# A change to a kernel

A Trainium2 kernel in raw Bass for eight cores. Each change is traced through the code before it is run; then its result is given, and at the end why.

## The inputs

From the reference program:

~~~python
kernel_name = 'mk_vit_tower_cls_d1_tok_img512_d41d87'
~~~

The reference program's inputs, by name, type and shape, before any split over the cores:

~~~text
x: float32 [16, 32, 32, 29]
cls_tok: float32 [1, 1, 512]
L0_tok_W: float32 [29, 512]
L0_attn_log_lambda: float32 [128]
L0_attn_B: float32 [128, 512]
L0_attn_C: float32 [512, 128]
L0_attn_log_dt: float32 []
L0_ffn_Wa: float32 [3, 160, 160]
L0_ffn_ba: float32 [3, 160]
L0_ffn_Ws: float32 [3, 160, 160]
L0_ffn_bs: float32 [3, 160]
~~~

## The kernel

This version passes the check below. Parts that the changes do not touch are left out, as marked.

~~~python
import math
from contextlib import ExitStack
import numpy as np
import concourse.bass as bass
from concourse import mybir
F32 = mybir.dt.float32
F32R = mybir.dt.float32r
BF16 = mybir.dt.bfloat16
I32 = mybir.dt.int32
ALU = mybir.AluOpType
ACT = mybir.ActivationFunctionType
AX = mybir.AxisListType
P = 128
# ... lines 14 to 18 left out
BLK = 32
NB = P // BLK
# ... lines 21 to 33 left out
GE = P + BLK
# ... lines 35 to 38 left out
F_MAIN, F_MAIN_REM, F_REM_MAIN, F_REM, F_W3, F_B3, F_END = np.cumsum([0, 2 * P, 2 * BLK, 2 * P, P, 3 * BLK, 1]).tolist()
# ... lines 40 to 59 left out
def after(eng, sem, count):
    if count > 0:
        eng.wait_ge(sem, count)
def vit_layer(nc, x_rep, x_nat, bw, lam, consts, peT_in, pe, wc, cls, ffn, wf, out):
    BATCH, D = out.shape[0], out.shape[2]
    TOK = out.shape[1] - 1
    NS = P
    F = x_nat.shape[1]
    GT = GROUP
    TPG = GT // P
    TILES = TOK // P
    G = BATCH * TOK // GT
# ... lines 72 to 78 stand in the diff
    def tile0(g):
        return TPG * ((g - 1) // BATCH)
    def h_index(g, c):
        return c if g == 1 else 1 + TPG * (g - 1) + c
    def pass_of(g):
        return [g in groups for groups in PASS].index(True) + 1
    def whole(p):
        return slice(h_index(PASS[p - 1][0], 0), h_index(PASS[p - 1][-1], tiles(PASS[p - 1][-1]) - 1) + 1)
# ... lines 87 to 101 left out
    ctx = ExitStack()
    with ctx:
        def sb(name, shape, dt=F32):
            return ctx.enter_context(nc.sbuf_tensor(name, shape, dt))
        def sem(name):
            return ctx.enter_context(nc.semaphore(name))
        BW = sb("BW", [P, DC, RG])
        W4T = sb("W4T", [P, DC, NB, BLK])
        lam_sb = sb("lam_sb", [P, 2 + NS + TILES])
        t_col = lam_sb[:, 2 + NS:]
        log_decay = sb("log_decay", [P, 2 + NS])
# ... lines 113 to 120 left out
        mean_ones = sb("mean_ones", [P, P])
        ones_row = sb("ones_row", [P, MOST])
        peT = sb("peT", [P, TILES, DC, P])
        pe_sb = sb("pe_sb", [P, TILES, D])
        BW2 = sb("BW2", [P, DC, RG])
        pe_u = sb("pe_u", [P, TILES, RG])
        wc_sb = sb("wc_sb", [P, 2 * D])
        W4, CT = wc_sb[:, 0:D], wc_sb[:, D:2 * D]
# ... lines 129 to 134 stand in the diff
        weight = sb("weight", [P, TILES, NS])
        cls_sb = sb("cls_sb", [P, D + DC])
        cls_st, cls_mv, cls_ve, cls_sd = (sb(n, [P, w]) for n, w in (("cls_st", 6), ("cls_mv", 2), ("cls_ve", 1), ("cls_sd", 1)))
        root_of_one = sb("root_of_one", [P, 1])
        cls_r = sb("cls_r", [P, 4])
        clsT = sb("clsT", [P, DC])
        carry_cls = sb("carry_cls", [P, 1])
# ... lines 142 to 148 left out
        xr = sb("xr", [P, G, GT])
        xT = sb("xT", [P, G, GT], F32R)
# ... lines 151 to 154 left out
        rs1 = sb("rs1", [P, 4, TPG])
        state_in = sb("state_in", [P, 2, TPG, NS])
# ... lines 157 to 176 left out
        over_flag = sb("over_flag", [P, 1], I32)
        slot_more = sb("slot_more", [P, MOST])
        sel = sb("sel", [P, 2, MOST, SLOTS], F32R)
        selT = sb("selT", [SLOTS, MOST, P], BF16)
        featT = sb("featT", [P, SLOTS], F32R)
        hid1 = sb("hid1", [P, 5, SLOTS])
        w3_of = sb("w3_of", [SLOTS, 3, RW])
# ... lines 184 to 192 stand in the diff
        ps_sel = bank[7]
        ld_bw, ld_lam, ld_k, ld_wc, ld_cls, ld_ffn, ld_wf = (
            sem(n) for n in ("ld_bw", "ld_lam", "ld_k", "ld_wc", "ld_cls", "ld_ffn", "ld_wf"))
        ld_peT = [sem(f"ld_peT{n}") for n in range(TILES // 2)]
        ld_pe = [sem(f"ld_pe{n}") for n in range(TILES // 2)]
        ld_xr = [sem(f"ld_xr{n}") for n in range(3)]
        ld_xn = [sem(f"ld_xn{n}") for n in range(3)]
        ones_ready, w_mean_ready, w_mean_sum, w_centred, r_ready, r_part, r_split = (
            sem(n) for n in ("ones_ready", "w_mean_ready", "w_mean_sum", "w_centred", "r_ready", "r_part", "r_split"))
        lam_exp, ld_step, clip_done, decay_exp, weight_ready, t_ready, room_left = (
# ... lines 203 to 209 stand in the diff
            sem(n) for n in ("first_hi", "first_split", "x_hi", "x_split", "u_ready", "w_doubled"))
        var_made = sem("var_made")
        var_summed, var_shifted, ve1_ready, sd1_ready = (sem(n) for n in ("var_summed", "var_shifted", "ve1_ready", "sd1_ready"))
        root1 = [sem(f"root1_{n}") for n in range(4)]
        state_scaled, state_turned, stateT_ready = (sem(n) for n in ("state_scaled", "state_turned", "stateT_ready"))
        h_ready, h_added, h_centre, h_squared, ve2_ready, sd2_ready, scale_done, o_scaled = (
            sem(n) for n in ("h_ready", "h_added", "h_centre", "h_squared", "ve2_ready", "sd2_ready", "scale_done", "o_scaled"))
        root2 = [sem(f"root2_{n}") for n in range(5)]
        thr_ready, either_done, pre_done, row_capped, add_marked, masks_done, active_done, sum_done = (
            sem(n) for n in ("thr_ready", "either_done", "pre_done", "row_capped", "add_marked", "masks_done", "active_done", "sum_done"))
        hits_done, max_done, nib_done, op_step, op_done, op_hi, op_split, feat_done, rows_ready = (
            sem(n) for n in ("hits_done", "max_done", "nib_done", "op_step", "op_done", "op_hi", "op_split", "feat_done", "rows_ready"))
        slots_ready, slot_done, over_step, over_ready = (
            sem(n) for n in ("slots_ready", "slot_done", "over_step", "over_ready"))
        sel_ready, gather_ready, selT_ready, gather_copied, selT_copied = (
            sem(n) for n in ("sel_ready", "gather_ready", "selT_ready", "gather_copied", "selT_copied"))
        l1_ready, relu1, w3_ready, w3_copied, l2_ready = (
            sem(n) for n in ("l1_ready", "relu1", "w3_ready", "w3_copied", "l2_ready"))
        ffn_zeroed, b2_main, b2_ready = (sem(n) for n in ("ffn_zeroed", "b2_main", "b2_ready"))
        res_done, res_rounded, res_back, delta_ready, spread_ready, o_done = (
            sem(n) for n in ("res_done", "res_rounded", "res_back", "delta_ready", "spread_ready", "o_done"))
        o_stored, o_restored = sem("o_stored"), sem("o_restored")
        last_scaled, pads_zeroed = sem("last_scaled"), sem("pads_zeroed")
        block = ctx.enter_context(nc.Block())
        def ps_c(n):
            return bank[2 if n == MAIN else 6]
        def ps_hid(n):
            return bank[0 if n == MAIN else 5][:, 0:4 * SLOTS].rearrange("p (k n) -> p k n", k=4)
        def ps_h2(n):
            return bank[0 if n == MAIN else 5][0:SLOTS, 0:2 * RW].rearrange("p (q r) -> p q r", q=2)
        def ps_rest(n):
# ... lines 241 to 250 stand in the diff
            first = 1 + P * tile0(g)
            return out[(g - 1) % BATCH, first:first + GT, :].rearrange("(c p) d -> p c d", p=P)
        @block.sync
        def _(sp):
            def load_x(part, groups):
                a, b = groups
                sp.dma_start(xr[:, a:b, :], x_rep[:, a * GT:b * GT].rearrange("p (g n) -> p g n", n=GT)
                             ).then_inc(ld_xr[part], 16)
                sp.dma_start(x_in[:, a:b, :, :],
                             x_nat[a * GT:b * GT, :].rearrange("(g c p) f -> p g c f", p=P, c=TPG)).then_inc(ld_xn[part], 16)
            def load_peT(n):
                sp.dma_start(peT[:, 2 * n:2 * n + 2, :, :], peT_in[:, 2 * n:2 * n + 2, :, :]).then_inc(ld_peT[n], 16)
            def load_pe(n):
                sp.dma_start(pe_sb[:, 2 * n:2 * n + 2, :],
                             pe[2 * P * n:2 * P * (n + 1), :].rearrange("(c p) d -> p c d", p=P)).then_inc(ld_pe[n], 16)
            sp.dma_start(lam_sb[:, :], lam).then_inc(ld_lam, 16)
            sp.dma_start(BW[:, :, :], bw).then_inc(ld_bw, 16)
            load_peT(0)
            sp.dma_start(xr[:, 0, :], x_rep[:, 0:GT]).then_inc(ld_xr[0], 16)
# ... lines 270 to 279 stand in the diff
            load_peT(3)
            load_pe(2)
            load_pe(3)
            load_x(2, (2, G))
            def halves(a, b):
                return ffn[:, a:b].rearrange("p (m k) -> p m k", m=2)
            sp.dma_start(w2_of[:, :, 0:P], halves(F_MAIN, F_MAIN_REM)).then_inc(ld_ffn, 16)
            sp.dma_start(w2_of[:, :, P:GE], halves(F_MAIN_REM, F_REM_MAIN)).then_inc(ld_ffn, 16)
            sp.wait_ge(ffn_zeroed, 1)
            sp.dma_start(w2_low[:, :, 0:P], halves(F_REM_MAIN, F_REM)).then_inc(ld_ffn, 16)
            for k in range(4):
                r = slice(BLK * k, BLK * (k + 1))
                sp.dma_start(w2_low[r, k // 2, P:GE], ffn[r, F_REM + BLK * k:F_REM + BLK * (k + 1)]).then_inc(ld_ffn, 16)
            for m in range(2):
                row = slice(NFEAT * m + NFEAT - 1, NFEAT * (m + 1))
                for o, q in ((0, 0), (1, 1), (2, 1)):
                    main, low = F_W3 + BLK * q + 2 * o + m, F_W3 + 2 * BLK + 2 * o + m
                    r = slice(BLK * (2 * q + m), BLK * (2 * q + m + 1))
                    sp.dma_start(w3_rows[row, o, 0:P], ffn[:, main:main + 1].rearrange("p o -> o p"), allow_slow_non_contiguous=True
                                 ).then_inc(ld_ffn, 16)
                    sp.dma_start(w3_rows[row, o, P:GE], ffn[r, low:low + 1].rearrange("p o -> o p"), allow_slow_non_contiguous=True
                                 ).then_inc(ld_ffn, 16)
                sp.dma_start(w3_rows[row, :, GE:GE + 1], ffn[m:m + 5:2, F_B3:F_END].unsqueeze(0), allow_slow_non_contiguous=True).then_inc(ld_ffn, 16)
            def store(g, cols):
                sp.dma_start(rows_of(g)[:, :, cols], o_sb[:, h_index(g, 0):h_index(g, TPG), cols]).then_inc(o_stored, 16)
            for g in range(1, G):
                sp.wait_ge(o_scaled, g)
                store(g, slice(0, OUT_LO))
                store(g, slice(RES_END, D))
            sp.wait_ge(o_done, 1)
            sp.dma_start(out[:, 0, :], o_sb[0:BATCH, TPG, :]).then_inc(o_stored, 16)
            store(1, slice(OUT_LO, RES_END))
            store(2, slice(OUT_LO, RES_END))
            sp.wait_ge(o_scaled, G)
            sp.wait_ge(last_scaled, 1)
            store(G, slice(0, OUT_LO))
            store(G, slice(RES_END, D))
            sp.wait_ge(o_done, 2)
            store(3, slice(OUT_LO, RES_END))
            sp.wait_ge(o_done, MAIN)
            store(G, slice(OUT_LO, RES_END))
            sp.wait_ge(over_ready, 1)
            again = sp.value_load(over_flag[0:1, 0:1], min_val=0, max_val=1)
            sp.wait_ge(o_stored, 16 * STORES)
            with sp.If(again > 0):
                sp.wait_ge(o_done, PASSES)
                for g in range(1, G + 1):
                    sp.dma_start(rows_of(g)[:, :, OUT_LO:RES_END],
                                 o_sb[:, h_index(g, 0):h_index(g, TPG), OUT_LO:RES_END]).then_inc(o_restored, 16)
                sp.dma_start(out[:, 0, :], o_sb[0:BATCH, TPG, :]).then_inc(o_restored, 16)
                sp.wait_ge(o_restored, 16 * (G + 1))
            sp.nop()
        @block.gpsimd
        def _(pool):
            g_ = nc.gpsimd
            g_.iota(t_row[:, :], pattern=[[1, TOK]], base=0, channel_multiplier=0,
                    allow_small_or_imprecise_dtypes=True).then_inc(t_ready, 1)
            g_.memset(ones_bf[:, :], 1.0)
            pool.wait_ge(ld_bw, 16)
            g_.tensor_copy(BW2[:, :, 0:NS], BW[:, :, 0:NS])
            g_.tensor_scalar(BW2[:, :, NS:RG], BW[:, :, NS:RG], 2.0, None, ALU.mult).then_inc(w_doubled, 1)
            g_.memset(w2_low[:, :, P:GE], 0.0)
            g_.memset(w3_rows[:, :, :], 0.0).then_inc(ffn_zeroed, 1)
            g_.memset(feat_rows[:, :, :].bitcast(F32), 0.0).then_inc(rows_zeroed, 1)
            pool.wait_ge(rows_zeroed, 1)
            def split_x(g):
                pool.wait_ge(ld_xr[min(g - 1, 2)], 16)
                g_.tensor_scalar(xT[:, g - 1, :], xr[:, g - 1, :], 1.0, None, ALU.mult).then_inc(x_hi, 1)
                pool.wait_ge(x_hi, g - 1)
# ... lines 349 to 354 stand in the diff
            pool.wait_ge(bf_ready, 1)
            pool.wait_ge(wf_hi, 1)
            r = slice(BLK, KF)
            g_.tensor_tensor(w_feat[r, :, :], wf_sb[r, :, :], w_feat[r, :, :].bitcast(F32), ALU.subtract).then_inc(wf_split, 1)
            pool.wait_ge(wf_split, 1)
            r = slice(0, KF)
# ... lines 361 to 363 left out
            g_.tensor_tensor(b2_rows[r, P:GE], w_feat[r, 7, 0:BLK].bitcast(F32), w_feat[r, 7, BLK:2 * BLK].bitcast(F32), ALU.add
                             ).then_inc(b2_ready, 1)
            for g in range(1, G + 1):
                if g + 2 <= G:
                    split_x(g + 2)
                nt, T, mine = tiles(g), slice(0, tiles(g)), own(g)
# ... lines 370 to 374 left out
                g_.tensor_tensor(op_y[:, T, :], op_c[:, T, :], rs2[:, 4, T].unsqueeze(2).to_broadcast([P, nt, 2]), ALU.mult
# ... lines 376 to 380 left out
                g_.tensor_tensor(feat[:, T, 5:8:2], op_y[:, T, :], feat[:, T, 4:8:2].bitcast(F32), ALU.subtract).then_inc(op_split, 1)
                g_.tensor_scalar(out_scale[:, mine], rs2[:, 4, T], 1.0, None, ALU.add)
                g_.tensor_tensor(out_bias[:, mine], h_neg[:, mine], rs2[:, 4, T], ALU.mult).then_inc(scale_done, 1)
# ... lines 384 to 389 left out
        def _(act):
            a = nc.scalar
            act.wait_ge(ld_lam, 16)
            a.activation(lam_sb[:, 0:2 + NS], lam_sb[:, 0:2 + NS], ACT.Exp).then_inc(lam_exp, 1)
            for n in range(HALVES):
                mine = slice(TPG * n, TPG * (n + 1))
                act.wait_ge(clip_done, 2 * n + 1)
# ... lines 397 to 407 stand in the diff
                a.activation(sd1[:, :], ve1[:, :], ACT.Sqrt).then_inc(sd1_ready, 1)
            def sqrt2(g):
                act.wait_ge(h_squared, h_index(g, tiles(g) - 1) + 1)
                after(act, thr_ready, g - 1)
                a.activation(sd2[:, 0:tiles(g)], h_sq[:, own(g)], ACT.Sqrt, bias=eps_col[:, 0:1], scale=1.0 / D ** 3).then_inc(sd2_ready, 1)
            def square(g, c):
# ... lines 414 to 423 left out
            def copy_gather(n):
                act.wait_ge(gather_ready, n)
                a.copy(featT[0:KF, :], ps_c(n)[0:KF, P:P + SLOTS]).then_inc(gather_copied, 1)
# ... lines 427 to 430 left out
            def copy_w3(n):
                act.wait_ge(w3_ready, n)
                after(act, res_done, n - 1)
                a.copy(w3_of[:, :, :], ps_w3(n).rearrange("p (o r) -> p o r", o=3)).then_inc(w3_copied, 1)
            def copy_selT(n, p, part):
                act.wait_ge(selT_ready, turns(n - 1) + part + 1)
                after(act, spread_ready, n - 1)
                first = part * (width(p) - TPG)
# ... lines 439 to 453 stand in the diff
                g, e = s + 1, s + 2
                if s == 0:
                    square(g, 0)
                    sqrt1(e)
                    square(g, 1)
                    square(g, 2)
                    square(g, 3)
                    copy_pe(TPG)
                    copy_pe(TPG + 1)
                    square(g, TPG)
                    sqrt2(g)
                    copy_pe(TPG + 2)
                    copy_pe(TPG + 3)
# ... lines 467 to 515 left out
        def _(dve):
            v = nc.vector
            v.memset(mean_ones[:, :], 1.0 / D).then_inc(ones_ready, 1)
# ... lines 519 to 525 left out
            v.tensor_scalar(log_decay[:, :], lam_sb[:, 0:2 + NS], lam_sb[:, 1:2], -1.0, ALU.mult, ALU.mult).then_inc(ld_step, 1)
            v.tensor_scalar(rate[:, :], lam_sb[:, 0:1], lam_sb[:, 1:2], 0.0, ALU.mult, ALU.max).then_inc(ld_step, 1)
            dve.wait_ge(ld_step, 2)
            v.tensor_scalar(log_decay[:, :], log_decay[:, :], 0.0, None, ALU.min).then_inc(ld_step, 1)
            def clip(n):
                for c in range(TPG * n, TPG * (n + 1)):
                    ins = v.tensor_scalar(weight[:, c, :], log_decay[:, 2:2 + NS], t_col[:, c:c + 1], -30.0, ALU.mult, ALU.max)
                ins.then_inc(clip_done, 1)
            def clip_turned(n):
                cols = slice(GT * n, GT * (n + 1))
                v.tensor_scalar(ratio[:, cols], t_row[:, cols], log_decay[:, 0:1], 30.0, ALU.mult, ALU.add).then_inc(room_left, 1)
                dve.wait_ge(room_left, n + 1)
# ... lines 538 to 564 stand in the diff
                dve.wait_ge(cls_step, 1)
                v.bn_aggr(cls_mv[:, :], cls_st[:, :]).then_inc(cls_step, 1)
                dve.wait_ge(cls_step, 2)
                v.tensor_scalar(clsT[:, :], cls_sb[:, D:D + DC], cls_mv[:, 0:1], None, ALU.subtract).then_inc(clsT_ready, 1)
                v.tensor_scalar(cls_ve[:, :], cls_mv[:, 1:2], EPS, None, ALU.add).then_inc(cls_step, 1)
            def cls_norm(k):
                if k == 0:
                    dve.wait_ge(cls_root, 1)
                    v.reciprocal(cls_r[:, 0:1], cls_sd[:, :]).then_inc(cls_step, 1)
                elif k == 1:
                    dve.wait_ge(cls_step, 4)
                    v.tensor_tensor(cls_r[:, 1:2], cls_r[:, 0:1], cls_r[:, 0:1], ALU.mult).then_inc(cls_step, 1)
                elif k == 2:
                    dve.wait_ge(cls_step, 5)
                    v.scalar_tensor_tensor(cls_r[:, 2:3], cls_r[:, 1:2], -0.5, cls_ve[:, :], ALU.mult, ALU.mult).then_inc(cls_step, 1)
                else:
                    dve.wait_ge(cls_step, 6)
                    v.scalar_tensor_tensor(cls_r[:, 3:4], cls_r[:, 2:3], 1.5, cls_r[:, 0:1], ALU.add, ALU.mult).then_inc(cls_step, 1)
            def cls_carry():
# ... lines 584 to 595 stand in the diff
                dve.wait_ge(var_made, g)
                v.reduce_sum(q_sum[:, :], q_prod[:, :, :], axis=AX.X).then_inc(var_summed, 1)
            def u_var_pe(g):
                t0 = tile0(g)
                dve.wait_ge(var_summed, g)
                v.scalar_tensor_tensor(ve1[:, :], q_sum[:, :], 1.0 / D, var_pe[:, t0:t0 + TPG], ALU.mult, ALU.add).then_inc(var_shifted, 1)
            def u_var_eps(g):
                dve.wait_ge(var_shifted, g)
                v.tensor_scalar(ve1[:, :], ve1[:, :], 0.0, EPS, ALU.max, ALU.add).then_inc(ve1_ready, 1)
            def newton(k, sems, n, t, sd, ve, nt):
# ... lines 606 to 609 left out
                elif k == 1:
                    ins = v.tensor_tensor(t[:, 1, 0:nt], t[:, 0, 0:nt], t[:, 0, 0:nt], ALU.mult)
                elif k == 2:
                    ins = v.scalar_tensor_tensor(t[:, 2, 0:nt], t[:, 1, 0:nt], -0.5, ve, ALU.mult, ALU.mult)
                else:
                    ins = v.scalar_tensor_tensor(t[:, 3, 0:nt], t[:, 2, 0:nt], 1.5, t[:, 0, 0:nt], ALU.add, ALU.mult)
                ins.then_inc(sems[k], 1)
            def newton1(k, g):
                if k == 0:
                    dve.wait_ge(sd1_ready, g)
                newton(k, root1, g, rs1, sd1[:, :], ve1[:, :], TPG)
            def threshold(g):
                nt, T, mine = tiles(g), slice(0, tiles(g)), own(g)
# ... lines 623 to 627 left out
                v.scalar_tensor_tensor(rs2[:, 1, T], ve2[:, T], HALF / 2, rs2[:, 0, T], ALU.mult, ALU.mult).then_inc(root2[1], 1)
                dve.wait_ge(root2[1], g)
                v.scalar_tensor_tensor(rs2[:, 2, T], sd2[:, T], HALF / 2, rs2[:, 1, T], ALU.mult, ALU.add).then_inc(root2[2], 1)
                dve.wait_ge(root2[2], g)
                dve.wait_ge(h_centre, g)
                v.tensor_tensor(thr[:, T], rs2[:, 2, T], h_neg[:, mine], ALU.subtract).then_inc(thr_ready, 1)
            def refine(g, k):
                T = slice(0, tiles(g))
                if k == 0:
                    v.scalar_tensor_tensor(rs2[:, 3, T], rs2[:, 1, T], -1.0 / HALF, rs2[:, 0, T], ALU.mult, ALU.mult).then_inc(root2[3], 1)
                else:
                    dve.wait_ge(root2[3], g)
                    v.scalar_tensor_tensor(rs2[:, 4, T], rs2[:, 3, T], 1.5, rs2[:, 0, T], ALU.add, ALU.mult).then_inc(root2[4], 1)
            def weigh_marks(g):
                nt, T, mine = tiles(g), slice(0, tiles(g)), own(g)
                dve.wait_ge(h_added, h_index(g, nt - 1) + 1)
                v.tensor_tensor(either[:, T, :], h1[:, mine, 1:2].to_broadcast([P, nt, 2]), h1[:, mine, 1:3], ALU.max).then_inc(either_done, 1)
                dve.wait_ge(either_done, g)
                v.tensor_tensor(pre[:, T, :], either[:, T, :], h1[:, mine, 0:1].to_broadcast([P, nt, 2]), ALU.min).then_inc(pre_done, 1)
                if nt > TPG:
                    dve.wait_ge(pre_done, g)
                    v.tensor_tensor(pre[:, TPG, :], pre[:, TPG, :], row_cap.to_broadcast([P, 2]), ALU.min).then_inc(row_capped, 1)
            def u_scale(g, c):
# ... lines 651 to 657 stand in the diff
                cols = slice(part * GT // 2, (part + 1) * GT // 2)
                first = tile0(g) * P
                dve.wait_ge(state_turned, TPG * g)
                if part:
                    dve.wait_ge(stateT_ready, 2 * g - 1)
                    start = stateT[:, g % 2, GT // 2 - 1:GT // 2]
                elif tile0(g):
# ... lines 665 to 670 left out
                v.tensor_tensor_scan(stateT[:, g % 2, cols], ratio[:, first + cols.start:first + cols.stop], ps_scan[:, cols],
                                     start, ALU.mult, ALU.add).then_inc(stateT_ready, 1)
            def h_add(g, c):
# ... lines 674 to 678 left out
                v.scalar_tensor_tensor(h1[:, i, :], ps_h[i % 2][:, :], 1.0, base, ALU.mult, ALU.add,
                                       accum_out=h_sum[:, i:i + 1]).then_inc(h_added, 1)
            def h_eps(g):
                dve.wait_ge(h_squared, h_index(g, tiles(g) - 1) + 1)
                v.tensor_scalar(ve2[:, 0:tiles(g)], h_sq[:, own(g)], 1.0 / D ** 3, EPS, ALU.mult, ALU.add).then_inc(ve2_ready, 1)
                v.tensor_scalar(h_neg[:, own(g)], h_sum[:, own(g)], -1.0 / D, None, ALU.mult).then_inc(h_centre, 1)
            def mark_active(g):
                nt, T, mine = tiles(g), slice(0, tiles(g)), own(g)
                def hits(c):
                    return v.scalar_tensor_tensor(first_hit[:, c, :], h1[:, h_index(g, c), ALU_LO:ALU_LO + FIELDS * NIB],
                                                  thr[:, c:c + 1], nib_w, ALU.is_gt, ALU.mult)
# ... lines 690 to 697 left out
                run = slice(whole(pass_of(g)).start, mine.stop)
                v.tensor_tensor_scan(active_sum[:, run], ones_row[:, 0:run.stop - run.start], active[:, run], 0.0, ALU.mult, ALU.add
# ... lines 700 to 704 left out
                v.tensor_tensor(masks[:, mine, 1], active[:, mine], masks[:, mine, 0].bitcast(F32), ALU.subtract).then_inc(masks_done, 1)
# ... lines 706 to 708 left out
            def features(g, k):
                nt, T, mine = tiles(g), slice(0, tiles(g)), own(g)
# ... lines 711 to 714 left out
                elif k == 1:
                    dve.wait_ge(max_done, g)
                    v.tensor_scalar(hit_pos[:, T, :], hit_max[:, T, :], -1.0, float(NIB), ALU.mult, ALU.add).then_inc(nib_done, 1)
                elif k == 2:
                    dve.wait_ge(nib_done, g)
                    v.scalar_tensor_tensor(feat[:, T, 0:4], hit_max[:, T, :], 0.0, hit_pos[:, T, :], ALU.is_gt, ALU.mult
                                           ).then_inc(feat_done, 1)
                else:
# ... lines 723 to 726 left out
                    for m in range(2):
                        ins = v.tensor_tensor(
                            feat_rows[:, mine, 0:KF].rearrange("p c (d f) -> p c d f", d=2)[:, :, :, NFEAT * m:NFEAT * (m + 1)],
                            feat[:, T, :].bitcast(F32).unsqueeze(2).to_broadcast([P, nt, 2, NFEAT]),
                            masks[:, mine, m:m + 1].bitcast(F32).unsqueeze(3).to_broadcast([P, nt, 2, NFEAT]), ALU.mult)
                    ins.then_inc(rows_ready, 1)
            def number_slots(g):
                nt = tiles(g)
                dve.wait_ge(slots_ready, g)
                v.scalar_tensor_tensor(slot_of[:, own(g)], active[:, own(g)], SLOT_BASE, ps_sel[:, 0:nt], ALU.mult, ALU.add
# ... lines 737 to 755 left out
            def scale_last(which):
                dve.wait_ge(scale_done, G)
                for c in which:
                    i = h_index(G, c)
                    ins = v.tensor_scalar(o_sb[:, i, :], h1[:, i, :], out_scale[:, i:i + 1], out_bias[:, i:i + 1], ALU.mult, ALU.add)
# ... lines 761 to 770 left out
            def result(n, k):
                def dot(o, q):
                    return v.scalar_tensor_tensor(terms[:, o, :], ps_h2(n)[:, q, 0:GE + 1], 0.0, w3_of[:, o, 0:GE + 1], ALU.max, ALU.mult,
# ... lines 774 to 784 left out
                elif k == 3:
# ... lines 786 to 788 left out
                    v.tensor_scalar(delta[:, 2 * NIB:DELTA], res[:, 2:3], HALF, HALF, ALU.is_gt, ALU.mult)
# ... lines 790 to 794 left out
            def add_result(n, p):
                nt = width(p)
                dve.wait_ge(spread_ready, n)
                dve.wait_ge(o_scaled, PASS[p - 1][-1])
                if p == MAIN:
                    dve.wait_ge(last_scaled, 1)
# ... lines 801 to 812 stand in the diff
            u_var_pe(1)
            u_var_eps(1)
            for k in range(4):
# ... lines 816 to 830 stand in the diff
            u_var_sum(2)
            u_var_pe(2)
            u_var_eps(2)
            for s in range(G + 1):
                g, e = s + 1, s + 2
                if s == 0:
# ... lines 837 to 842 left out
                    u_scale(e, 0)
                    u_scale(e, 1)
                    u_scale(e, 2)
                    u_scale(e, 3)
# ... lines 847 to 864 left out
                elif s < G - 1:
# ... lines 866 to 870 left out
                    u_scale(e, 0)
                    u_scale(e, 1)
                    u_scale(e, 2)
                    u_scale(e, 3)
# ... lines 875 to 947 left out
        def _(pe_):
            t = nc.tensor
            pe_.wait_ge(ones_ready, 1)
            for _ in range(WARM):
                t.matmul(bank[7][:, 0:P], mean_ones[:, :], mean_ones[:, :], start=True, stop=True)
            pe_.wait_ge(ld_bw, 16)
            t.matmul(bank[6][:, 0:DC * BLK], mean_ones[:, :], BW[:, :, NS:RG], start=True, stop=True).then_inc(w_mean_ready, 1)
            for _ in range(WARM_MORE):
                t.matmul(bank[7][:, 0:P], mean_ones[:, :], mean_ones[:, :], start=True, stop=True)
# ... lines 957 to 978 stand in the diff
            def scan(g):
                after(pe_, stateT_ready, 2 * (g - 1))
                for c in range(TPG):
                    pe_.wait_ge(state_scaled, TPG * (g - 1) + c + 1)
                    t.transpose(ps_scan[:, c * P:(c + 1) * P], state_in[:, g % 2, c, :], ident).then_inc(state_turned, 1)
            def hidden(g, c):
# ... lines 985 to 988 left out
                if c < TPG:
                    t.matmul(ps_h[i % 2][:, :], xT[:, g - 1, c * P:(c + 1) * P], w_x[:, :], start=True, stop=False)
                    t.matmul(ps_h[i % 2][:, :], stateT[:, g % 2, c * P:(c + 1) * P], CT, start=False, stop=True
                             ).then_inc(h_ready, 1)
                else:
                    pe_.wait_ge(cls_ready, 1)
                    t.matmul(ps_h[i % 2][:, :], stateT_cls[:, :], CT, start=True, stop=True).then_inc(h_ready, 1)
            def keep_busy(n):
                pe_.wait_ge(h_added, h_index(G, TPG) - 1)
                for _ in range(n):
                    t.matmul(ps_h[h_index(G, TPG) % 2][:, :], xT[:, G - 1, 0:P], w_x[:, :], start=True, stop=True)
            def fill(i, n):
                pe_.wait_ge(h_added, i - 1)
                for _ in range(n):
                    t.matmul(ps_h[i % 2][:, 0:P], mean_ones[:, :], mean_ones[:, :], start=True, stop=True)
# ... lines 1004 to 1012 left out
            def gather_tiles(n, p, c0, c1):
                first = whole(p).start
                for c in range(c0, c1):
                    ins = t.matmul(ps_c(n)[0:KF, P:P + SLOTS], feat_rows[:, first + c, :], sel[:, n % 2, c, :],
# ... lines 1017 to 1019 left out
            def gather_group(g):
# ... lines 1021 to 1023 left out
                if g == 1:
                    pe_.wait_ge(pe_copied, TILES)
# ... lines 1026 to 1030 left out
            def turn_selection(n, p, part):
                after(pe_, selT_copied, turns(n - 1) + part)
                first = part * (width(p) - TPG)
                if part == 0 and p == 1:
                    t.transpose(ps_cls, sel[:, n % 2, TPG, :].bitcast(F32), ident)
                for c in range(TPG):
                    ins = t.transpose(ps_sel[0:SLOTS, c * P:(c + 1) * P], sel[:, n % 2, first + c, :].bitcast(F32), ident)
# ... lines 1038 to 1045 left out
            def pick_w3(n):
                pe_.wait_ge(state_scaled, TPG * G)
# ... lines 1048 to 1055 left out
                    ins = t.matmul(ps_h2(n)[:, q, 0:GE], hid1[:, 4, :], w2_low[:, q, :], start=False, stop=True)
                ins.then_inc(l2_ready, 1)
            def spread(n, p):
                pe_.wait_ge(delta_ready, n)
                pe_.wait_ge(selT_copied, turns(n))
                for c in range(width(p)):
                    ins = t.matmul(ps_c(n)[:, c * DELTA:(c + 1) * DELTA], selT[:, c, :], delta[:, 0:DELTA], start=True, stop=True)
# ... lines 1063 to 1092 stand in the diff
                g, e = s + 1, s + 2
                if s == 1:
                    pe_.wait_ge(wf_split, 1)
                    pe_.wait_ge(wf_hi, 1)
                    pe_.wait_ge(b2_ready, 1)
                    pe_.wait_ge(pads_zeroed, 1)
                    pe_.wait_ge(ld_ffn, 16 * 21)
                if s == 0:
                    hidden(g, TPG)
                    project_pe(TPG)
                    project_pe(TPG + 1)
                    scan(e)
                    project_pe(TPG + 2)
                    project_pe(TPG + 3)
                    hidden(e, 0)
                    for c in range(TPG):
                        embed(e + 1, c)
# ... lines 1110 to 1113 left out
                elif s == 1:
# ... lines 1115 to 1120 left out
                    for c in range(TPG):
                        embed(e + 1, c)
# ... lines 1123 to 1171 left out
def ffn_layout(Wa, ba, Ws, bs):
    pipes = ((Wa, ba), (Ws, bs))
    w = np.zeros((P, F_END), np.float32)
    wf = np.zeros((2, BLK, 8, P), np.float32)
    main, main_rem = np.zeros((P, 2, P), np.float32), np.zeros((P, 2, BLK), np.float32)
    rem_main, rem = np.zeros((P, 2, P), np.float32), np.zeros((P, P), np.float32)
    w3 = np.zeros((P, 3, BLK), np.float32)
    for m, (wm, bm) in enumerate(pipes):
        main[:, m, :] = wm[1, 0:P, 0:P].T
        main_rem[:, m, :] = wm[1, P:, 0:P].T
        for q in range(2):
            k = 2 * q + m
            r = slice(BLK * k, BLK * (k + 1))
            rem_main[r, q, :] = wm[1, 0:P, P:].T
            rem[r, r] = wm[1, P:, P:].T
            for chunk, cols, rows in ((k, slice(0, P), slice(0, P)), (4, r, slice(P, P + BLK))):
# ... lines 1188 to 1196 left out
        for o, row, q in ((0, RESULT, 0), (1, RESULT, 1), (2, RESULT + 1, 1)):
            r = slice(BLK * (2 * q + m), BLK * (2 * q + m + 1))
# ... lines 1199 to 1201 left out
    for first, part in ((F_MAIN, main), (F_MAIN_REM, main_rem), (F_REM_MAIN, rem_main), (F_REM, rem), (F_W3, w3)):
        w[:, first:first + part[0].size] = part.reshape(P, -1)
    return w, wf.reshape(2 * BLK, 8, P)
def kernel(x, cls_tok, L0_tok_W, L0_attn_log_lambda, L0_attn_B, L0_attn_C, L0_attn_log_dt,
# ... lines 1206 to 1212 left out
    W, B, C = np.asarray(L0_tok_W), np.asarray(L0_attn_B), np.asarray(L0_attn_C)
    cls_row = np.asarray(cls_tok).reshape(-1)
    D, NS = W.shape[1], B.shape[0]
    DC = D // P
    def chunks(a):
        return a.T.reshape(DC, P, -1).transpose(1, 0, 2)
    W_pad = np.zeros((BLK, D), np.float32)
    W_pad[:feats] = W
    lam = np.zeros((P, 2 + NS + tok // P), np.float32)
    lam[:, 0] = np.asarray(L0_attn_log_lambda)
    lam[:, 1] = np.asarray(L0_attn_log_dt)
    lam[:, 2:2 + NS] = np.asarray(L0_attn_log_lambda)[None, :]
    lam[:, 2 + NS:] = 1 + np.arange(tok).reshape(-1, P).T
# ... lines 1226 to 1228 left out
    shared = {
# ... lines 1230 to 1232 left out
        "peT": pe_centred.reshape(tok // P, P, DC, P).transpose(3, 0, 2, 1),
        "pe": pe,
        "wc": np.concatenate([np.tile(W_pad, (NB, 1)), C.T], axis=1),
        "cls": np.concatenate([np.tile(cls_row[None, :], (P, 1)), cls_row.reshape(DC, P).T], axis=1),
# ... lines 1237 to 1241 left out
    for c in range(CORES):
        x_nat = x[c * share:(c + 1) * share].reshape(share, -1, GROUP, feats).transpose(1, 0, 2, 3)
        x_nat = np.ascontiguousarray(x_nat).reshape(share * tok, feats)
        x_pad = np.zeros((BLK, share * tok), np.float32)
        x_pad[:feats] = x_nat.T
        maps.append(dict(x_rep=np.tile(x_pad, (NB, 1)), x_nat=x_nat, **shared))
    names = ("x_rep", "x_nat", "bw", "lam", "consts", "peT", "pe", "wc", "cls", "ffn", "wf")
# ... lines 1249 to 1253 left out
~~~

## The check

Each version is built for the chip and then run in the instruction-level simulator with its race detector on. The run must end, and the outputs must be finite and agree with the reference within bounds. A version can fail by a data race, a semaphore race, a deadlock, NaN or inf, wrong values, a read of memory that it has not written, or a refusal by the build. The simulator fills memory that was never written with NaN and refuses most reads of bytes that still belong to an earlier tile.

## Change 1, to the kernel above

~~~diff
--- before.py
+++ after.py
@@ -72,7 +72,7 @@
     HALVES = TILES // TPG
     DC = D // P
     RG = NS + BLK
-    WARM, WARM_MORE, WARM_ON = 7, 3, 16
+    WARM, WARM_MORE, WARM_ON = 10, 4, (4, 3, 3)
     assert D == 512 and F <= BLK - 1 and TILES == 2 * TPG
     def tiles(g):
         return TPG + 1 if g == 1 else TPG
@@ -129,6 +129,7 @@
         w_x = sb("w_x", [P, D], F32R)
         w_mean = sb("w_mean", [P, BLK])
         r_x = sb("r_x", [P, RG], F32R)
+        r_neg = sb("r_neg", [P, RG], F32R)
         rate = sb("rate", [P, 1])
         t_row = sb("t_row", [P, TOK])
         ratio = sb("ratio", [P, TOK])
@@ -184,9 +185,10 @@
         terms = sb("terms", [SLOTS, 3, GE + 1])
         res, res_up, res_int = sb("res", [SLOTS, 3]), sb("res_up", [SLOTS, 2]), sb("res_int", [SLOTS, 2])
         delta = sb("delta", [SLOTS, DELTA + 1], BF16)
-        u_ps = ctx.enter_context(nc.psum_tensor("u_ps", [P, 1024], F32))
-        bank = [u_ps[:, 0:512], u_ps[:, 512:1024]]
-        bank += [ctx.enter_context(nc.psum_tensor(f"bank{n}", [P, 512], F32)) for n in range(2, 8)]
+        u_ps = ctx.enter_context(nc.psum_tensor("u_ps", [P, 6 * 512], F32))
+        first = [u_ps[:, 512 * n:512 * (n + 1)] for n in range(6)]
+        last = [ctx.enter_context(nc.psum_tensor(f"bank{n}", [P, 512], F32)) for n in range(6, 8)]
+        bank = first[0:3] + [first[5], last[0]] + first[3:5] + last[1:2]
         ps_scan = bank[2]
         ps_h = bank[3:5]
         ps_cls = bank[5][0:SLOTS, 0:P]
@@ -203,7 +205,7 @@
             sem(n) for n in ("lam_exp", "ld_step", "clip_done", "decay_exp", "weight_ready", "t_ready", "room_left"))
         cls_step, cls_root, clsT_ready, cls_state, cls_ready = (
             sem(n) for n in ("cls_step", "cls_root", "clsT_ready", "cls_state", "cls_ready"))
-        pe_proj, pe_copied = sem("pe_proj"), sem("pe_copied")
+        pe_proj, pe_copied, r_negated = sem("pe_proj"), sem("pe_copied"), sem("r_negated")
         w_hi, w_split, wf_hi, wf_split, rows_zeroed, bf_ready = (
             sem(n) for n in ("w_hi", "w_split", "wf_hi", "wf_split", "rows_zeroed", "bf_ready"))
         first_hi, first_split, x_hi, x_split, u_ready, w_doubled = (
@@ -241,10 +243,12 @@
             return ps_c(n)[:, 2 * P:2 * P + SLOTS]
         def ps_w3(n):
             return bank[1 if n == MAIN else 0][0:SLOTS, 0:3 * RW]
+        def u_first(c):
+            return bank[(0, 1, 5, 6)[c]][:, 0:RG]
         def u_tile(c):
             return bank[c // 2][:, (c % 2) * RG:(c % 2 + 1) * RG]
         def ps_pe(k):
-            return bank[(3 if k < TPG else 5) + k % 2][:, 0:RG]
+            return u_first(k) if k < TPG else bank[5 + k % 2][:, 0:RG]
         def own(g):
             return slice(h_index(g, 0), h_index(g, 0) + tiles(g))
         def rows_of(g):
@@ -270,10 +274,10 @@
             load_peT(1)
             sp.dma_start(k_sb[:, :], consts).then_inc(ld_k, 16)
             sp.dma_start(x_in[:, 0, :, :], x_nat[0:GT, :].rearrange("(c p) f -> p c f", p=P)).then_inc(ld_xn[0], 16)
+            sp.dma_start(wc_sb[:, :], wc).then_inc(ld_wc, 16)
+            load_x(1, (1, 2))
             sp.dma_start(cls_sb[:, :], cls).then_inc(ld_cls, 16)
-            sp.dma_start(wc_sb[:, :], wc).then_inc(ld_wc, 16)
             load_pe(0)
-            load_x(1, (1, 2))
             load_peT(2)
             load_pe(1)
             sp.dma_start(wf_sb[:, :, :], wf).then_inc(ld_wf, 16)
@@ -349,6 +353,7 @@
                 g_.tensor_tensor(xT[64:P, g - 1, :], xr[64:P, g - 1, :], xT[64:P, g - 1, :].bitcast(F32), ALU.subtract
                                  ).then_inc(x_split, 1)
                 pool.wait_ge(x_split, g - 1)
+            pool.wait_ge(state_scaled, 1)
             split_x(2)
             pool.wait_ge(ld_k, 16)
             g_.tensor_copy(ntri_bf[:, :], k_sb[:, C_NTRI:C_SLOT]).then_inc(bf_ready, 1)
@@ -397,11 +402,15 @@
                 a.activation(weight[:, mine, :], weight[:, mine, :], ACT.Exp).then_inc(decay_exp, 1)
                 act.wait_ge(clip_done, 2 * n + 2)
                 a.activation(ratio[:, GT * n:GT * (n + 1)], ratio[:, GT * n:GT * (n + 1)], ACT.Exp, scale=-1.0).then_inc(decay_exp, 1)
-                if n == 0:
-                    act.wait_ge(ld_xr[0], 16)
-                    a.copy(xT[:, 0, :], xr[:, 0, :]).then_inc(first_hi, 1)
+            act.wait_ge(ones_ready, 1)
+            a.activation(root_of_one[:, :], mean_ones[:, 0:1], ACT.Sqrt)
+            act.wait_ge(ld_xr[0], 16)
+            a.copy(xT[:, 0, :], xr[:, 0, :]).then_inc(first_hi, 1)
             def copy_pe(k):
-                act.wait_ge(pe_proj, k + 1)
+                if k < TPG:
+                    act.wait_ge(state_scaled, TPG)
+                else:
+                    act.wait_ge(pe_proj, k - TPG + 1)
                 a.copy(pe_u[:, k, :], ps_pe(k)).then_inc(pe_copied, 1)
             def sqrt1(g):
                 act.wait_ge(ve1_ready, g)
@@ -439,15 +448,11 @@
                 if part == 0 and p == 1:
                     a.copy(selT[:, TPG, :], ps_cls)
                 a.copy(selT[:, first:first + TPG, :], ps_sel[0:SLOTS, :].rearrange("p (c t) -> p c t", t=P)).then_inc(selT_copied, 1)
-            copy_pe(0)
-            copy_pe(1)
-            act.wait_ge(ones_ready, 1)
-            a.activation(root_of_one[:, :], mean_ones[:, 0:1], ACT.Sqrt)
-            copy_pe(2)
             act.wait_ge(cls_step, 3)
             a.activation(cls_sd[:, :], cls_ve[:, :], ACT.Sqrt).then_inc(cls_root, 1)
-            copy_pe(3)
             sqrt1(1)
+            for k in range(TPG):
+                copy_pe(k)
             act.wait_ge(ld_wf, 16)
             a.copy(w_feat[0:KF, :, :], wf_sb[:, :, :]).then_inc(wf_hi, 1)
             for s in range(G + 1):
@@ -538,27 +543,27 @@
                 v.tensor_scalar(ratio[:, cols], ratio[:, cols], rate[:, 0:1], 0.0, ALU.min, ALU.max).then_inc(clip_done, 1)
             dve.wait_ge(ld_step, 3)
             clip(0)
+            dve.wait_ge(t_ready, 1)
+            clip_turned(0)
             dve.wait_ge(w_mean_ready, 1)
             v.reduce_sum(w_mean[:, :], bank[6][:, 0:DC * BLK].rearrange("p (c f) -> p f c", c=DC), axis=AX.X).then_inc(w_mean_sum, 1)
             dve.wait_ge(w_mean_sum, 1)
             v.tensor_tensor(W4T[:, :, :, :], BW[:, :, NS:RG].unsqueeze(2).to_broadcast([P, DC, NB, BLK]),
                             w_mean[:, :].unsqueeze(1).unsqueeze(1).to_broadcast([P, DC, NB, BLK]), ALU.subtract
                             ).then_inc(w_centred, 1)
-            dve.wait_ge(t_ready, 1)
-            clip_turned(0)
             clip(1)
             clip_turned(1)
+            dve.wait_ge(decay_exp, 1)
+            v.tensor_scalar(weight[:, 0:TPG, :], weight[:, 0:TPG, :], 1e6, 1.0, ALU.mult, ALU.min).then_inc(weight_ready, 1)
+            dve.wait_ge(decay_exp, 3)
+            v.tensor_scalar(weight[:, TPG:TILES, :], weight[:, TPG:TILES, :], 1e6, 1.0, ALU.mult, ALU.min).then_inc(weight_ready, 1)
+            dve.wait_ge(r_ready, 1)
+            v.tensor_copy(r_x[:, :], bank[2][:, 0:RG]).then_inc(r_part, 1)
+            dve.wait_ge(r_part, 1)
+            for r in (slice(BLK, 2 * BLK), slice(3 * BLK, P)):
+                v.tensor_tensor(r_x[r, :], bank[2][r, 0:RG], r_x[r, :].bitcast(F32), ALU.subtract).then_inc(r_split, 1)
             dve.wait_ge(first_hi, 1)
             v.tensor_tensor(xT[64:P, 0, :], xr[64:P, 0, :], xT[64:P, 0, :].bitcast(F32), ALU.subtract).then_inc(first_split, 1)
-            dve.wait_ge(decay_exp, 1)
-            v.tensor_scalar(weight[:, 0:TPG, :], weight[:, 0:TPG, :], 1e6, 1.0, ALU.mult, ALU.min).then_inc(weight_ready, 1)
-            dve.wait_ge(r_ready, 1)
-            v.tensor_copy(r_x[:, :], bank[5][:, 0:RG]).then_inc(r_part, 1)
-            dve.wait_ge(r_part, 1)
-            for r in (slice(BLK, 2 * BLK), slice(3 * BLK, P)):
-                v.tensor_tensor(r_x[r, :], bank[5][r, 0:RG], r_x[r, :].bitcast(F32), ALU.subtract).then_inc(r_split, 1)
-            dve.wait_ge(decay_exp, 3)
-            v.tensor_scalar(weight[:, TPG:TILES, :], weight[:, TPG:TILES, :], 1e6, 1.0, ALU.mult, ALU.min).then_inc(weight_ready, 1)
             def cls_mean():
                 dve.wait_ge(ld_cls, 16)
                 v.bn_stats(cls_st[:, :], cls_sb[:, 0:D]).then_inc(cls_step, 1)
@@ -584,12 +589,16 @@
                 dve.wait_ge(cls_step, 7)
                 dve.wait_ge(cls_state, 1)
                 v.tensor_tensor(carry_cls[:, :], bank[7][:, 0:1], cls_r[:, 3:4], ALU.mult).then_inc(cls_step, 1)
+            def cls_spread():
                 dve.wait_ge(cls_step, 8)
                 v.tensor_copy(stateT_cls[:, :], carry_cls[:, 0:1].to_broadcast([P, P])).then_inc(cls_ready, 1)
             def u_var(g):
                 dve.wait_ge(u_ready, g)
                 dve.wait_ge(ld_xn[min(g - 1, 2)], 16)
-                u_of_x = u_ps[:, :].rearrange("p (b n) -> p b n", b=2)[:, :, 0:2 * RG].rearrange("p b (k r) -> p b k r", k=2)
+                if g == 1:
+                    u_of_x = u_ps[:, :].rearrange("p (b n) -> p b n", b=2)[:, :, 0:1024].rearrange("p b (k r) -> p b k r", k=2)
+                else:
+                    u_of_x = u_ps[:, 0:1024].rearrange("p (b n) -> p b n", b=2)[:, :, 0:2 * RG].rearrange("p b (k r) -> p b k r", k=2)
                 v.tensor_tensor(q_prod[:, :, :].rearrange("p (b k) f -> p b k f", b=2), u_of_x[:, :, :, NS:NS + F],
                                 x_in[:, g - 1, :, :].rearrange("p (b k) f -> p b k f", b=2), ALU.mult).then_inc(var_made, 1)
             def u_var_sum(g):
@@ -651,7 +660,7 @@
                 if c == 0:
                     dve.wait_ge(root1[3], g)
                     after(dve, state_turned, TPG * (g - 2))
-                ins = v.scalar_tensor_tensor(state_in[:, g % 2, c, :], u_tile(c)[:, 0:NS], rs1[:, 3, c:c + 1],
+                ins = v.scalar_tensor_tensor(state_in[:, g % 2, c, :], (u_first(c) if g == 1 else u_tile(c))[:, 0:NS], rs1[:, 3, c:c + 1],
                                              weight[:, tile0(g) + c, :], ALU.mult, ALU.mult)
                 ins.then_inc(state_scaled, 1)
             def recur(g, part):
@@ -801,12 +810,12 @@
                 cols = o_sb[:, whole(p), OUT_LO:OUT_LO + DELTA]
                 v.scalar_tensor_tensor(cols, ps_c(n)[:, 0:nt * DELTA].rearrange("p (c k) -> p c k", k=DELTA), 2.0, cols,
                                        ALU.mult, ALU.add).then_inc(o_done, 1)
-            cls_mean()
             dve.wait_ge(ld_wc, 16)
             v.tensor_copy(w_x[:, :], W4).then_inc(w_hi, 1)
             dve.wait_ge(w_hi, 1)
             for r in (slice(BLK, 2 * BLK), slice(3 * BLK, P)):
                 v.tensor_tensor(w_x[r, :], W4[r, :], w_x[r, :].bitcast(F32), ALU.subtract).then_inc(w_split, 1)
+            cls_mean()
             dve.wait_ge(ld_k, 16)
             u_var(1)
             u_var_sum(1)
@@ -816,15 +825,16 @@
                 newton1(k, 1)
                 cls_norm(k)
             dve.wait_ge(weight_ready, 1)
-            u_scale(1, 0)
+            for c in range(TPG):
+                u_scale(1, c)
             cls_carry()
-            for c in range(1, TPG):
-                u_scale(1, c)
             dve.wait_ge(decay_exp, 4)
             dve.wait_ge(weight_ready, 2)
-            dve.wait_ge(cls_ready, 1)
+            dve.wait_ge(cls_step, 8)
             recur(1, 0)
             recur(1, 1)
+            v.tensor_scalar(r_neg[:, :], r_x[:, :].bitcast(F32), -1.0, None, ALU.mult).then_inc(r_negated, 1)
+            cls_spread()
             h_add(1, 0)
             h_add(1, 1)
             u_var(2)
@@ -957,22 +967,27 @@
             def project_pe(k):
                 pe_.wait_ge(w_doubled, 1)
                 pe_.wait_ge(ld_peT[k // 2], 16)
-                if k % TPG >= 2:
-                    pe_.wait_ge(pe_copied, k - 1)
+                if k >= TPG:
+                    pe_.wait_ge(pe_copied, max(k - 1, TPG))
                 for c in range(DC):
-                    ins = t.matmul(ps_pe(k), peT[:, k, c, :], BW2[:, c, :], start=(c == 0), stop=(c == DC - 1))
-                ins.then_inc(pe_proj, 1)
+                    ins = t.matmul(ps_pe(k), peT[:, k, c, :], BW2[:, c, :], start=(c == 0), stop=(c == DC - 1 and k >= TPG))
+                if k >= TPG:
+                    ins.then_inc(pe_proj, 1)
+            def embed_first(c):
+                if c == 0:
+                    pe_.wait_ge(first_split, 1)
+                    pe_.wait_ge(r_split, 2)
+                ins = t.matmul(u_first(c), xT[:, 0, c * P:(c + 1) * P], r_x[:, :], start=False, stop=True)
+                if c == TPG - 1:
+                    ins.then_inc(u_ready, 1)
             def embed(g, c):
                 if c == 0:
-                    if g == 1:
-                        pe_.wait_ge(ld_k, 16)
-                        pe_.wait_ge(first_split, 1)
-                        pe_.wait_ge(r_split, 2)
-                    else:
-                        pe_.wait_ge(x_split, g - 1)
-                        pe_.wait_ge(state_scaled, TPG * (g - 1))
+                    pe_.wait_ge(x_split, g - 1)
+                    pe_.wait_ge(state_scaled, TPG * (g - 1))
                 pe_.wait_ge(pe_copied, tile0(g) + c + 1)
                 t.matmul(u_tile(c), ident, pe_u[:, tile0(g) + c, :], start=True, stop=False)
+                if g == 2:
+                    t.matmul(u_tile(c), xT[:, 0, c * P:(c + 1) * P], r_neg[:, :], start=False, stop=False)
                 ins = t.matmul(u_tile(c), xT[:, g - 1, c * P:(c + 1) * P], r_x[:, :], start=False, stop=True)
                 if c == TPG - 1:
                     ins.then_inc(u_ready, 1)
@@ -1063,30 +1078,31 @@
                 ins.then_inc(spread_ready, 1)
             pe_.wait_ge(w_centred, 1)
             for c in range(DC):
-                ins = t.matmul(bank[5][:, 0:RG], W4T[:, c, :, :].rearrange("p n f -> p (n f)"), BW[:, c, :],
+                ins = t.matmul(bank[2][:, 0:RG], W4T[:, c, :, :].rearrange("p n f -> p (n f)"), BW[:, c, :],
                                start=(c == 0), stop=(c == DC - 1))
             ins.then_inc(r_ready, 1)
-            project_pe(0)
-            project_pe(1)
-            for c in range(2):
-                embed(1, c)
-                project_pe(2 + c)
-            embed(1, 2)
-            embed(1, 3)
+            for k in range(TPG):
+                project_pe(k)
+            for c in range(TPG):
+                embed_first(c)
+            def warm_on(k):
+                for _ in range(WARM_ON[k]):
+                    t.matmul(ps_h[0][:, 0:P], mean_ones[:, :], mean_ones[:, :], start=True, stop=True)
+            warm_on(0)
             pe_.wait_ge(clsT_ready, 1)
             for c in range(DC):
                 ins = t.matmul(bank[7][:, 0:1], BW[:, c, 0:NS], clsT[:, c:c + 1], start=(c == 0), stop=(c == DC - 1))
             ins.then_inc(cls_state, 1)
-            for _ in range(WARM_ON):
-                t.matmul(bank[6][:, 0:P], mean_ones[:, :], mean_ones[:, :], start=True, stop=True)
+            warm_on(1)
+            pe_.wait_ge(ld_k, 16)
             scan(1)
+            warm_on(2)
             pe_.wait_ge(w_split, 2)
-            embed(2, 0)
-            embed(2, 1)
             hidden(1, 0)
             hidden(1, 1)
-            embed(2, 2)
-            embed(2, 3)
+            pe_.wait_ge(r_negated, 1)
+            for c in range(TPG):
+                embed(2, c)
             hidden(1, 2)
             hidden(1, 3)
             for s in range(G + 1):
~~~

### Trace

1. The diff, hunk by hunk.
 - Warm-up counts: `WARM` 10, `WARM_MORE` 4, and `WARM_ON` becomes a tuple.
 - New SBUF tensor `r_neg` [128, RG], F32R.
 - PSUM: `u_ps` grows to six banks and the `bank` list is permuted.
 - New semaphore `r_negated`.
 - `u_first(c)`, and `ps_pe(k)` for k < 4.
 - SP load order: `wc`, `load_x(1, ...)`, `cls`.
 - Pool: a wait on `state_scaled` before `split_x(2)`.
 - ACT: `root_of_one` and the `xT` copy move; `copy_pe(0..3)` wait on `state_scaled`, and sit after `sqrt1(1)`.
 - DVE prologue reordered; r is read from `bank[2]` instead of `bank[5]`.
 - `cls_carry` split, `u_var` and `u_scale` get g == 1 forms, the `r_neg` write is added.
 - PE: `project_pe`, `embed_first`, `embed`, the prologue.

2. Banks. With RG = NS + BLK = 160 and physical blocks f0..f5 in `u_ps`, `first[0:3] + [first[5], last[0]] + first[3:5] + last[1:2]` gives bank 0..7 = f0, f1, f2, f5, p6, f3, f4, p7. Eight distinct banks, 16 KiB in total, which is all of PSUM. `u_first(0..3)` is f0, f1, f3, f4, columns 0:160.

3. Does `u_var(1)` index the right columns? `u_ps` split with b=2 has n = 1536. `[:, :, 0:1024]` is f0,f1 for b=0 and f3,f4 for b=1; `k=2` gives r = 512. Then `NS:NS+F` falls in each `u_first(c)`, c = 2b+k. For g ≥ 2 `u_ps[:, 0:1024]` gives f0,f1 with two RG blocks each, as `u_tile` does. The free dimensions remain (2, 2, F), as before the change. Correct.

4. Accumulation. `project_pe(k)` for k < 4 starts with `start=(c == 0)` and no stop; `embed_first(c)` adds with `start=False, stop=True`. By the Trainium skill's PSUM page, a first matmul clears bits over its whole bank, so would another group's start wipe one? The four groups lie in four different banks, and in between PE starts no other group there. The partial sums survive.

5. Older data in these banks. Bank 6 held the w_mean product; DVE reads it, waits `w_mean_sum`, then raises `w_centred`, and PE waits `w_centred` before any projection. Bank 2 holds r: PE waits `r_ready`'s reader through `r_split, 2` in `embed_first(0)`, long before `scan(1)` writes bank 2. While DVE reads bank 2, PE writes 0, 1, 5, 6. No collision.

6. Values of group 2. `copy_pe(k)`, k < 4, now stores pe projection plus x0·r in `pe_u[:, k, :]`. The three matmuls of `embed(2, c)` add `pe_u`, `xT[:, 0]·r_neg` and `xT[:, 1]·r_x`. `r_neg` is -1 times the already rounded `r_x`, so the second cancels x0·r up to fp32 rounding. Would a later group read the polluted tiles? All groups' result columns are stored by 1, 2, 3 and G, so G = 4 and BATCH = 2 (TILES = 8, GROUP = 512). tile0 is 0, 0, 4, 4; only g = 2 reads tiles 0..3 through `embed`. Tiles 4..7 are plain projections. The sum is right.

7. Is `r_neg` read only after it is written, and `r_x` complete when read? PE waits `r_negated, 1` before `embed(2, 0)`. DVE writes it in program order after `recur(1, 1)`. Its reading of `r_x` is a same-engine read after write, which the skill's VectorE page says needs a semaphore. DVE waited `u_ready, 1` in `u_var(1)`, and PE raised that after waiting `r_split, 2`. The chain orders it.

8. ACT against DVE and PE. `copy_pe(0..3)` wait `state_scaled, 4`, so DVE's `u_scale(1, 0..3)` has finished with the four banks, and its `u_var(1)` is earlier, waited through `var_made`. DVE then reads bank 7 (`cls_carry`), 2 (`recur`), 3 and 4 (`h_add`): none of 0, 1, 5, 6. `embed(2, 0)` and `(2, 1)` write bank 0 at `pe_copied` ≥ 1 and 2, `embed(2, 2)` writes bank 1 at ≥ 3. Copy 0 is the bank 0 reader, copy 1 the bank 1 reader, both done by then.

9. Second-half projections. `max(k - 1, TPG)`: k=4 waits 4, k=5 waits 4, k=6 waits 5, k=7 waits 6. Banks 5, 6, 5, 6; copies 4 and 5 free them at `pe_copied` 5 and 6. `pe_proj` counts from 1 at k=4, matching `k - TPG + 1`. `embed(3, c)` waits 5..8. Counts agree, and the unchanged wait on `TILES` still sees eight copies.

10. Warm matmuls. `warm_on` writes bank 3 columns 0:128 before `hidden(1, 0)` writes it with `start=True` on the same PE queue. DVE reads bank 3 only after `h_ready`. Bank 3 has no earlier reader. Clear.

11. Deadlock. Pool now waits `state_scaled, 1`; everything DVE needs from Pool up to there is `t_ready`, `w_doubled`, both raised earlier. ACT before `copy_pe` needs `clip_done` 1..4, `ld_xr[0]`, `cls_step` 3 and `ve1_ready` 1. DVE: `clip(0)`, `clip_turned(0)`, `clip(1)`, `clip_turned(1)` raise `clip_done` 1..4 in that order; its waits on `decay_exp` 1 and 3 follow all four. `first_hi` needs only ACT after decay. `cls_mean` precedes `u_var(1)`, and PE's `clsT_ready` wait comes after `embed_first(3)` raised `u_ready`. `cls_carry` waits `cls_state`, raised before `scan(1)`, whose four `state_scaled` counts are already given.

12. PE then: `hidden(1, 0)`, `hidden(1, 1)`, `r_negated`, `embed(2)`. DVE raises `r_negated` before `h_add(1, 0)`. `x_split, 1` comes from Pool after `state_scaled` 1; `pe_copied` from ACT after 4. DVE's `u_var(2)` comes after two `h_add`, whose `h_ready` PE raised before `embed(2)`. No cycle.

13. The cls state. DVE now waits `cls_step, 8` in place of `cls_ready` before `recur(1, 0)`. That covers `carry_cls`; `stateT_cls` is written afterwards by `cls_spread`, and PE waits `cls_ready` in `hidden(1, 4)`. The line that picks `start` for g = 1 is left out; nothing printed shows it reading `stateT_cls`.

14. Remaining operands. `ident` is first used in `scan(1)`, behind the new `ld_k` wait. `r_neg` adds 640 bytes per partition. Reordered loads keep their own semaphores. `r_neg`'s `tensor_scalar` is one SBUF input to SBUF. `weight` clamps still follow `decay_exp` 1 and 3. These close.

15. Weighing. No fault follows from the printed lines. The riskiest new access is PE overwriting bank 0 in `embed(2, 0)` while ACT and DVE had been reading the first embeddings; `pe_.wait_ge(pe_copied, tile0(g) + c + 1)` together with `pe_.wait_ge(state_scaled, TPG * (g - 1))` closes it. The residual doubt is the left-out `start` line of step 13. The forecast is a pass.

Verdict before the run: it passes the check (chance of passing: 85 in 100).

### Result

The version passed the check.

## Why change 1 passed

A near version failed with a data race:

~~~text
PsumBankConflict: PSUM bank conflict (core 0): DVE READ(u_ps) and the earlier PE WRITE(u_ps) both use PSUM bank 3, partitions 0-31, and nothing orders them: the earlier instruction is PE instruction #29 and engine DVE is only synchronized with PE instructions through #19.
Prior Instruction I-1514 :  PE Matmult out=[dt.float32@u_ps_set+1536:[[3072, 128], [1, 160]]] in=[dt.float32@BW2_set+160:[[640, 128], [1, 160]], dt.float32@peT_set+1152:[[4096, 128], [1, 128]]] start_tensor_calc=False stop_tensor_calc=False tile_size=(128, 128) tile_position=(0, 0) 
[cut]
~~~

From that version to this one:

~~~diff
--- before.py
+++ after.py
@@ -559,8 +559,8 @@
             v.tensor_scalar(weight[:, TPG:TILES, :], weight[:, TPG:TILES, :], 1e6, 1.0, ALU.mult, ALU.min).then_inc(weight_ready, 1)
             dve.wait_ge(r_ready, 1)
-            v.tensor_copy(r_x[:, :], bank[5][:, 0:RG]).then_inc(r_part, 1)
+            v.tensor_copy(r_x[:, :], bank[2][:, 0:RG]).then_inc(r_part, 1)
             dve.wait_ge(r_part, 1)
             for r in (slice(BLK, 2 * BLK), slice(3 * BLK, P)):
-                v.tensor_tensor(r_x[r, :], bank[5][r, 0:RG], r_x[r, :].bitcast(F32), ALU.subtract).then_inc(r_split, 1)
+                v.tensor_tensor(r_x[r, :], bank[2][r, 0:RG], r_x[r, :].bitcast(F32), ALU.subtract).then_inc(r_split, 1)
             dve.wait_ge(first_hi, 1)
             v.tensor_tensor(xT[64:P, 0, :], xr[64:P, 0, :], xT[64:P, 0, :].bitcast(F32), ALU.subtract).then_inc(first_split, 1)
@@ -1079,5 +1079,5 @@
             pe_.wait_ge(w_centred, 1)
             for c in range(DC):
-                ins = t.matmul(bank[5][:, 0:RG], W4T[:, c, :, :].rearrange("p n f -> p (n f)"), BW[:, c, :],
+                ins = t.matmul(bank[2][:, 0:RG], W4T[:, c, :, :].rearrange("p n f -> p (n f)"), BW[:, c, :],
                                start=(c == 0), stop=(c == DC - 1))
             ins.then_inc(r_ready, 1)
~~~

The tightest place is PSUM. The change keeps four first-group sums open at once, one per bank: `u_first(c)` returns `bank[(0, 1, 5, 6)[c]]`, and `project_pe(k)` for k < 4 can write there before DVE has finished with r. Bank 5 used to hold r as well. In the passing version r is built and read in `bank[2][:, 0:RG]`, a bank that none of the four projections touches, and its next PE writer, `scan(1)`, comes after `embed_first(0)` has waited `r_split, 2`.

The near version left r in `bank[5]`, which the new list maps to `first[3]`. Its message shows exactly that bank: a PE write at `u_ps_set+1536` (3 × 512), 160 columns, from `peT_set+1152`, and 1152 = 2·512 + 128, so `project_pe(2)`, c = 1. The DVE instruction is cut off, but the message's numbers identify it. PE #29 is the tenth matmul after #19 (four in `project_pe(0)`, four in `project_pe(1)`, two in `project_pe(2)`), so #19 is the last r matmul, the one that raises `r_ready`. Between that wait and `u_ready` DVE reads PSUM only for r, and of those reads only the `tensor_copy` covers partitions 0-31. PE waits for no r reader between `r_ready` and that projection; the projection would also overwrite r itself.

The deciding rule, two engines on one bank × quadrant must be ordered, is in the message and on the Trainium skill's PSUM page. Group 2 stays right because `r_neg` removes the x0·r that `copy_pe` now stores.

On a chip. No chip run of this version is shown, and a pass in the simulator leaves that open.

The trace in hindsight. The forecast was right. Step 5 decided it: "While DVE reads bank 2, PE writes 0, 1, 5, 6", the separation that the near version lacks. Steps 4 and 6 rightly close the open accumulation and the `r_neg` cancellation.

No printed line contradicts a conclusion of the trace. Step 12's "`pe_copied` from ACT after 4" is short for after `state_scaled` 4, the wait in `copy_pe`; of `pe_copied`, `embed(2, 0)` itself waits only for 1. Step 11's list of what ACT needs before `copy_pe` leaves out `ld_lam`, a load, and `ones_ready`, which DVE's first instruction raises; neither can close a cycle.

Step 6 inferred G = 4 and BATCH = 2 from the stores; step 13 rested on the left-out `start` line. The pass settles that doubt for the simulator.

To carry over. When a change keeps more PSUM accumulations open at once or permutes a bank list, map every bank name to its physical bank and check each other engine's read of that bank against the new, earlier matmul writes.
